# A change to a kernel

A Trainium2 kernel in raw Bass. Each change is traced through the code before it is run; then its result is given, and at the end why.

## The inputs

The reference program's inputs, by name, type and shape:

~~~text
x: float32 [4, 512, 512]
itok_BxS_13_99985: int32 [4, 512]
ctx_2048: float32 [4, 512, 512]
L0_ffn_norm_w: float32 [512]
L0_ffn_gate_w: float32 [32, 512]
L0_ffn_w13: float32 [32, 512, 512]
L0_ffn_w2: float32 [32, 256, 512]
L0_ffn_shared_gate_w: float32 [512, 256]
L0_ffn_shared_up_w: float32 [512, 256]
L0_ffn_shared_down_w: float32 [256, 512]
~~~

## The kernel

This version passes the check below. Parts that the changes do not touch are left out, as marked.

~~~python
from contextlib import ExitStack
import concourse.bass as bass
from concourse import mybir
F32 = mybir.dt.float32
F32R = mybir.dt.float32r
BF16 = mybir.dt.bfloat16
I32 = mybir.dt.int32
U32 = mybir.dt.uint32
ALU = mybir.AluOpType
ACT = mybir.ActivationFunctionType
AX = mybir.AxisListType
P = 128
D = 512
C = D // P
TOKENS = 2048
G = TOKENS // P
E1 = 4
VOCAB = 25000
PER_EXPERT = VOCAB // E1
E2 = 32
K = 4
INNER = 256
CI = INNER // P
CAP = 2 * TOKENS * K // E2
MAX1 = 20
MAX2 = 96
MIN_PAIRS = 8
BACK1 = 7
BACK2 = 3
BACK_ADD = 8
RING = 4
MIN_QUADS = MIN_PAIRS // 2
TILE_BASE = P
STEP_PAIRS1 = MAX1 // 2 + 1
STEP_PAIRS = MAX2 // 2 + 1
STEP_ADDS = (MAX2 + BACK_ADD) // 2 + 1
PAD = P
LN_EPS = 1e-5
RMS_EPS = 1e-6
W_SETS = 3
HL = C + CI
WARM = 24
class Memory:
    pass
class Tile:
    def __init__(self, pair, off):
        self.off = off
        self.n = 2 * pair + off
        self.half = pair + off // 2
        self.par = off % 2
class Slot:
    def __init__(self, quad, off, rel):
        self.rel = rel
        self.n = RING * quad + off
        self.par = off % 2
        self.ring = off % RING
        self.turn = quad + off // RING
def wait(eng, sem, value):
    if isinstance(value, int) and value <= 0:
        return
    eng.wait_ge(sem, value)
def pipeline(eng, pairs, skews, emit, look=lambda pair: None):
    deepest = max(s for _, s in skews)
    first = (deepest + 3) // 2
    for pair in range(first):
        look(pair)
        for b in range(2):
            for part, s in skews:
                if 2 * pair + b - s >= 0:
                    emit(part, Tile(pair, b - s))
    if callable(pairs):
        pairs = pairs()
    with eng.Fori(first, pairs) as pair:
        look(pair)
        for b in range(2):
            for part, s in skews:
                emit(part, Tile(pair, b - s))
    look(pairs)
    for b in range(deepest):
        for part, s in skews:
            if b - s < 0:
                emit(part, Tile(pairs, b - s))
def pipeline4(eng, quads, skews, emit, look=lambda pair: None):
    deepest = max(s for _, s in skews)
    first = (deepest + 2 * RING - 1) // RING
    def body(quad):
        for u in range(RING // 2):
            look(2 * quad + u)
            for b in range(2):
                for part, s in skews:
                    t = Slot(quad, 2 * u + b - s, b - s)
                    if not isinstance(t.n, int) or t.n >= 0:
                        emit(part, t)
    for quad in range(first):
        body(quad)
    with eng.Fori(first, quads) as quad:
        body(quad)
    look(2 * quads)
    for b in range(deepest):
        for part, s in skews:
            if b - s < 0:
                emit(part, Slot(quads, b - s, b - s))
class Chain:
    def __init__(self, eng, sem):
        self.eng, self.sem, self.n = eng, sem, 0
    def __call__(self, ins):
        self.n += 1
        ins.then_inc(self.sem, 1)
        self.eng.wait_ge(self.sem, self.n)
def tensors(nc, m, top):
    sb = m.sb
    m.ident = sb("ident", [P, P], F32, top)
    m.before = sb("before", [P, P], F32, top)
    m.ones = sb("ones", [P, P], F32, top)
    m.ones_b = sb("ones_b", [P, P], BF16, top)
    m.before_b = sb("before_b", [P, P], BF16, top)
    m.iota_row = sb("iota_row", [P, P], F32, top)
    m.part_id = sb("part_id", [P, 1], F32, top)
    m.pad_row = sb("pad_row", [P, 1], F32, top)
    m.minus_half = sb("minus_half", [P, 2], F32, top)
    m.tokcol = sb("tokcol", [P, G], F32, top)
    m.normw = sb("normw", [P, D], F32, top)
    m.ghl = sb("ghl", [P, C, 2 * E2], F32R, top)
    m.gather1 = sb("gather1", [P, MAX1], I32, top)
    m.scatter1 = sb("scatter1", [P, MAX1], I32, top)
    m.tab1 = sb("tab1", [1, 2, STEP_PAIRS1], I32, top)
    m.gather2 = sb("gather2", [P, MAX2 + RING], I32, top)
    m.scatter2 = sb("scatter2", [P, MAX2], I32, top)
    m.weight2 = sb("weight2", [P, MAX2], F32, top)
    m.tab2 = sb("tab2", [1, 4, STEP_ADDS], I32, top)
    m.topw = sb("topw", [P, G, K], F32, top)
    m.last_part = sb("last_part", [P, P], F32, top)
    m.wh_s = sb("wh_s", [P, HL, D], F32R, top)
    m.wl_s = sb("wl_s", [P, HL, D], F32R, top)
    m.both = sb("both", [P, (RING + 1) * D], F32, top)
    m.tokens = m.both[:, 0:RING * D].rearrange("p (b n) -> p b n", b=RING)
def number_of_pairs(eng, entry, most):
    return eng.value_load(entry, min_val=0, max_val=most // 2 - MIN_PAIRS) + MIN_PAIRS
def number_of_quads(eng, entry):
    return eng.value_load(entry, min_val=0, max_val=MAX2 // RING - MIN_QUADS) + MIN_QUADS
def pack(dve, k, packed, entries, back, base, pairs):
    two = entries.rearrange("p (q b) -> p b q", b=2)
    digit = lambda i: two[:, i % 2, i // 2:i // 2 + pairs]
    k(dve.tensor_copy(packed, digit(back)))
    for i in range(back - 1, -1, -1):
        k(dve.scalar_tensor_tensor(out=packed, in0=packed, scalar=float(base), in1=digit(i), op0=ALU.mult, op1=ALU.add))
def looked_up(eng, row, back, base, found):
    def look(pair):
        v = eng.value_load(row[:, bass.ds(pair, 1)], min_val=0, max_val=base ** (back + 1) - 1)
        for i in range(back + 1):
            found[i - back] = (v // base ** i) % base
    return look
def semaphores(nc, stack, prefix, names):
    return {n: stack.enter_context(nc.semaphore(prefix + n)) for n in names}
def three_products(pe, acc, left_hi, left_lo, right_hi, right_lo, start, stop):
    pe.matmul(acc, left_hi, right_hi, start=start, stop=False)
    pe.matmul(acc, left_hi, right_lo, start=False, stop=False)
    return pe.matmul(acc, left_lo, right_hi, start=False, stop=stop)
def keep_busy(pe, m, acc, times):
    for _ in range(times):
        pe.matmul(acc[:, 0:P], m.ones_b[:], m.before_b[:], start=True, stop=True)
def build(nc, m):
    with ExitStack() as top:
        m.sb = lambda name, shape, dt, stack: stack.enter_context(nc.sbuf_tensor(name, shape, dt))
        tensors(nc, m, top)
        m.s = {n: top.enter_context(nc.semaphore(n)) for n in (
            "consts", "chain0", "chain1", "ctx_hi", "ctx_split", "gate_hi", "gate_split", "counted",
            "onehot", "table", "tid_loaded", "norm_loaded", "gate_loaded", "sh_loaded", "sh_hi", "prefix", "zero_pad",
            "ctx_loaded0", "ctx_loaded1", "ctx_loaded2", "ctx_loaded3", "carried", "sh_lo", "listed", "ranked", "counts", "stored",
            "rows0", "rows1", "rows2", "rows3")}
        m.carry = lambda eng: eng.sem_inc(m.s["carried"], 1)
        with ExitStack() as st:
            m.cth = m.sb("cth", [P, E1, C, D], F32R, st)
            m.ctl = m.sb("ctl", [P, E1, C, D], F32R, st)
            context(nc, m)
        with ExitStack() as st:
            m.wh = m.sb("wh", [P, W_SETS, HL, D], F32R, st)
            m.wl = m.sb("wl", [P, W_SETS, HL, D], F32R, st)
            m.raw = m.sb("raw", [P, 2, HL, D], F32, st)
            shared_routing_and_experts(nc, m)
def context(nc, m):
    with ExitStack() as st:
        def sb(name, shape, dt=F32):
            return m.sb(name, shape, dt, st)
        def ps(name, shape):
            return st.enter_context(nc.psum_tensor(name, shape, F32))
        s = semaphores(nc, st, "c_", (
            "gx0", "gx1", "xr", "stat1", "mv1", "var1", "rstd1", "h", "t1",  "t1hi", "t1lo", "g1", "sil", "a",
            "bias1", "t2", "t2hi", "t2lo", "g2", "x1", "stat2", "mv2", "var2", "rstd2", "affine", "x2", "hn", "base",  "hb0", "hb1", "gi", "si"))
        gx, hbs = (s["gx0"], s["gx1"]), (s["hb0"], s["hb1"])
        KEPT = 8
        xg = m.tokens[:, 0:2]
        xr = sb("c_xr", [P, KEPT, D])
        h = sb("c_h", [P, 2, D])
        halves = sb("c_halves", [P, 4, 2, C, P], F32R)
        hth, htl, ath, atl = (halves[:, i] for i in range(4))
        a = sb("c_a", [P, 2, D])
        x1 = sb("c_x1", [P, 2, D])
        x2 = m.tokens[:, 2:4]
        hb = sb("c_hb", [P, 2, 2, D])
        stat = sb("c_stat", [P, 2, 2, 6])
        mv = sb("c_mv", [P, 2, 2, 2])
        rs1 = sb("c_rs1", [P, 2, 3])
        rs2 = sb("c_rs2", [P, 2, 4])
        affine = sb("c_affine", [P, 2, 3])
        gidx = sb("c_gidx", [P, 2], I32)
        sidx = sb("c_sidx", [P, 2], I32)
        ps_t1, ps_t2, ps_z = (ps(n, [P, D]) for n in ("ps_t1", "ps_t2", "ps_z"))
        ps_y = [ps(f"ps_y{i}", [P, D]) for i in range(2)]
        ps_prefix, ps_table = (ps(n, [P, D]) for n in ("ps_prefix", "ps_table"))
        ps_cnt, ps_rank = ps_prefix[:, 0:E1], ps_prefix[:, E1:E1 + G * E1]
        ps_list = ps_table[:, 0:MAX1]
        SHARED = 6
        STATIC = 12
        craw = sb("craw", [P, E1, C, D])
        sraw = sb("sraw", [P, HL, D])
        graw = sb("graw", [P, C, E2])
        zeros = m.both[:, RING * D:]
        tidi = sb("tidi", [P, G], I32)
        tidf = sb("tidf", [P, G])
        M = sb("M1", [P, G, E1], BF16)
        reach = sb("reach1", [P, E1 + 1, G])
        slots = sb("slots1", [P, G, E1])
        row = sb("row1", [P, 8, E1])
        rowi = sb("row1i", [P, E1], I32)
        sel = sb("sel1", [P, 4, G])
        seli = sb("sel1i", [P, 3, G], I32)
        hot = halves[:].rearrange("p i b c n -> p (i b c n)")[:, 0:G * (P + MAX1)].rearrange("p (g n) -> p g n", g=G)
        tabf = sb("tab1f", [P, 3, MAX1])
        cmp = sb("cmp1", [1, MAX1 + 1, E1])
        tbf = sb("tb1f", [1, 2, BACK1 + MAX1 + 1])
        block = st.enter_context(nc.Block())
        def moving(n):
            return not isinstance(n, int) or n >= STATIC
        def piece(n):
            return slice(2 * (n - SHARED), 2 * (n - SHARED) + 2)
        @block.sync
        def _(sp):
            sp.dma_start(tidi[:], m.tid).then_inc(m.s["tid_loaded"], 16)
            for e in range(E1):
                sp.dma_start(craw[:, e], m.ctx_w[e]).then_inc(m.s[f"ctx_loaded{e}"], 16)
                if e == 0:
                    sp.dma_start(graw[:], m.gate_w).then_inc(m.s["gate_loaded"], 16)
            for q in gx:
                sp.wait_ge(q, 16)
            sp.dma_start(m.normw[:], m.norm_w.to_broadcast([P, D])).then_inc(m.s["norm_loaded"], 16)
            sp.dma_start(sraw[:, 0:C, 0:INNER], m.sg.rearrange("(c p) n -> p c n", p=P)).then_inc(m.s["sh_loaded"], 16)
            sp.dma_start(sraw[:, 0:C, INNER:D], m.su.rearrange("(c p) n -> p c n", p=P)).then_inc(m.s["sh_loaded"], 16)
            sp.dma_start(sraw[:, C:HL, :], m.sd.rearrange("(c p) n -> p c n", p=P)).then_inc(m.s["sh_loaded"], 16)
            sp.wait_ge(m.s["consts"], 2)
            sp.dma_start(m.out[TOKENS:TOKENS + PAD, :], zeros).then_inc(m.s["zero_pad"], 16)
            sp.wait_ge(m.s["zero_pad"], 16)
            sp.wait_ge(s["hb0"], 16 * 8)
            sp.wait_ge(s["hb1"], 16 * 8)
            for i in range(RING):
                if i == 2:
                    sp.wait_ge(m.s["stored"], 1)
                sp.dma_start(m.tokens[:, i], m.hb_dram[i * P:(i + 1) * P, 0:D]).then_inc(m.s[f"rows{i}"], 16)
        @block.gpsimd
        def _(pool):
            k = Chain(pool, m.s["chain0"])
            k(nc.gpsimd.memset(m.ones[:], 1.0))
            nc.gpsimd.memset(m.ones_b[:], 1.0)
            nc.gpsimd.affine_select(out=m.ident[:], in_=m.ones[:], compare_op=ALU.is_equal, fill=0.0, base=0,
                                    pattern=[[-1, P]], channel_multiplier=1)
            k(nc.gpsimd.affine_select(out=m.before[:], in_=m.ones[:], compare_op=ALU.is_gt, fill=0.0, base=0,
                                      pattern=[[1, P]], channel_multiplier=-1))
            nc.gpsimd.tensor_copy(m.before_b[:], m.before[:])
            nc.gpsimd.iota(m.iota_row[:], pattern=[[1, P]], base=0, channel_multiplier=0,
                           allow_small_or_imprecise_dtypes=True)
            nc.gpsimd.iota(m.tokcol[:], pattern=[[P, G]], base=1, channel_multiplier=1,
                           allow_small_or_imprecise_dtypes=True)
            nc.gpsimd.iota(m.pad_row[:], pattern=[[0, 1]], base=TOKENS + 1, channel_multiplier=1,
                           allow_small_or_imprecise_dtypes=True).then_inc(m.s["consts"], 1)
            nc.gpsimd.iota(m.part_id[:], pattern=[[0, 1]], base=0, channel_multiplier=1,
                           allow_small_or_imprecise_dtypes=True)
            nc.gpsimd.affine_select(out=m.last_part[:], in_=m.ones[:], compare_op=ALU.is_equal, fill=0.0, base=1 - P,
                                    pattern=[[0, P]], channel_multiplier=1)
            nc.gpsimd.memset(m.minus_half[:], -0.5)
            k(nc.gpsimd.memset(zeros, 0.0))
            pool.sem_inc(m.s["consts"], 1)
            def pairs():
                pool.wait_ge(m.s["listed"], 2)
                return number_of_pairs(pool, m.tab1[0:1, 1, 0:1], MAX1)
            def emit(part, t):
                if part == "gather":
                    wait(pool, s["xr"], t.n - 1)
                    wait(pool, s["h"], t.n - 1)
                    wait(pool, gx[t.par], 16 * t.half)
                    if moving(t.n):
                        pool.wait_ge(s["gi"], t.n - STATIC + 1)
                        rows = gidx[:, t.par:t.par + 1]
                    else:
                        wait(pool, m.s["listed"], 1)
                        rows = m.gather1[:, t.n:t.n + 1]
                    m.carry(pool)
                    pool.indirect_dma_start(xg[:, t.par], None, m.x, bass.IndirectOffsetOnAxis(ap=rows, axis=0)).then_inc(gx[t.par], 16)
                elif part == "rstd1":
                    pool.wait_ge(s["mv1"], t.n + 1)
                    wait(pool, s["h"], t.n - 1)
                    m.carry(pool)
                    nc.gpsimd.tensor_scalar(rs1[:, t.par, 0:1], mv[:, 0, t.par, 1:2], 1.0, LN_EPS, ALU.mult, ALU.add).then_inc(s["var1"], 1)
                    pool.wait_ge(s["var1"], t.n + 1)
                    nc.gpsimd.tensor_tensor(rs1[:, t.par, 1:2], rs1[:, t.par, 0:1], m.minus_half[:, 0:1], ALU.pow).then_inc(s["rstd1"], 1)
                    pool.wait_ge(s["rstd1"], t.n + 1)
                    m.carry(pool)
                    nc.gpsimd.tensor_scalar(rs1[:, t.par, 2:3], mv[:, 0, t.par, 0:1], rs1[:, t.par, 1:2], -1.0,
                                            ALU.mult, ALU.mult).then_inc(s["bias1"], 1)
                elif part == "rstd2":
                    pool.wait_ge(s["mv2"], t.n + 1)
                    wait(pool, s["x2"], t.n - 1)
                    m.carry(pool)
                    var = mv[:, 1, t.par, 1:2]
                    nc.gpsimd.tensor_scalar(rs2[:, t.par, 0:1], var, 1.0, LN_EPS, ALU.mult, ALU.add)
                    nc.gpsimd.tensor_scalar(rs2[:, t.par, 1:2], var, 1.0 + RMS_EPS, RMS_EPS * LN_EPS, ALU.mult, ALU.add).then_inc(s["var2"], 1)
                    pool.wait_ge(s["var2"], t.n + 1)
                    nc.gpsimd.tensor_tensor(rs2[:, t.par, 2:4], rs2[:, t.par, 0:2], m.minus_half[:], ALU.pow).then_inc(s["rstd2"], 1)
                    pool.wait_ge(s["rstd2"], t.n + 1)
                    m.carry(pool)
                    nc.gpsimd.tensor_scalar(affine[:, t.par, 0:1], rs2[:, t.par, 2:3], 1.0, None, ALU.add)
                    nc.gpsimd.tensor_scalar(affine[:, t.par, 1:3], rs2[:, t.par, 2:4], mv[:, 1, t.par, 0:1], -1.0,
                                            ALU.mult, ALU.mult).then_inc(s["affine"], 1)
                elif part == "scatter":
                    wait(pool, hbs[t.par], 16 * t.half)
                    pool.wait_ge(s["si"], t.n + 1)
                    pool.wait_ge(s["hn"], t.n + 1)
                    pool.wait_ge(s["base"], t.n + 1)
                    m.carry(pool)
                    pool.indirect_dma_start(m.hb_dram, bass.IndirectOffsetOnAxis(ap=sidx[:, t.par:t.par + 1], axis=0),
                                            hb[:, t.par].rearrange("p a n -> p (a n)"), None,
                                            bounds_check=TOKENS - 1, oob_is_err=False).then_inc(hbs[t.par], 16)
            pipeline(pool, pairs, [("scatter", 10), ("rstd1", 2), ("rstd2", 7), ("gather", 0)], emit)
            m.carry(pool)
            count = number_of_pairs(pool, m.tab1[0:1, 1, 0:1], MAX1)
            for q in hbs:
                pool.wait_ge(q, 16 * count)
            pool.sem_inc(m.s["stored"], 1)
        @block.tensor
        def _(pe):
            pe.wait_ge(m.s["consts"], 1)
            pe.wait_ge(m.s["counted"], 1)
            for g in range(G):
                mm = pe.matmul(ps_cnt, m.ones_b[:], M[:, g, :], start=(g == 0), stop=(g == G - 1))
            mm.then_inc(m.s["counts"], 1)
            pe.matmul(ps_rank, m.before_b[:], M[:].rearrange("p g e -> p (g e)"), start=True, stop=False, skip_group_check=True)
            for g in range(1, G):
                mm = pe.matmul(ps_rank[:, g * E1:], m.ones_b[:], M[:, 0:G - g].rearrange("p g e -> p (g e)"), start=False,
                               stop=(g == G - 1), skip_group_check=True)
            mm.then_inc(m.s["ranked"], 1)
            for i in range(G):
                pe.wait_ge(m.s["onehot"], i // C + 1)
                mm = pe.matmul(ps_list, hot[:, i, 0:P], hot[:, i, P:P + MAX1], start=(i == 0), stop=(i == G - 1))
            mm.then_inc(m.s["table"], 1)
            pe.wait_ge(m.s["listed"], 2)
            pairs = number_of_pairs(pe, m.tab1[0:1, 1, 0:1], MAX1)
            expert = {}
            def turn(dst, src):
                for c in range(C):
                    mm = pe.transpose(dst[:, c * P:(c + 1) * P], src[:, c * P:(c + 1) * P], m.ident[:])
                return mm
            def product(dst, hi, lo, t):
                e = bass.ds(expert[t.off], 1)
                for c in range(C):
                    mm = three_products(pe, dst[:], hi[:, t.par, c], lo[:, t.par, c], m.cth[:, e, c, :], m.ctl[:, e, c, :],
                                        c == 0, c == C - 1)
                return mm
            def emit(part, t):
                if part == "t1":
                    if isinstance(t.n, int) and t.n <= 1:
                        pe.wait_ge(s["mv1"], 1)
                        keep_busy(pe, m, ps_z, WARM)
                    pe.wait_ge(s["h"], t.n + 1)
                    wait(pe, s["t1lo"], t.n)
                    turn(ps_t1, h[:, t.par]).then_inc(s["t1"], 1)
                elif part == "g1":
                    pe.wait_ge(m.s["ctx_split"], expert[t.off] + 1)
                    pe.wait_ge(s["t1lo"], t.n + 1)
                    wait(pe, s["a"], t.n)
                    product(ps_z, hth, htl, t).then_inc(s["g1"], 1)
                elif part == "t2":
                    pe.wait_ge(s["a"], t.n + 1)
                    wait(pe, s["t2lo"], t.n)
                    turn(ps_t2, a[:, t.par]).then_inc(s["t2"], 1)
                elif part == "g2":
                    pe.wait_ge(s["t2lo"], t.n + 1)
                    wait(pe, s["x1"], t.n - 1)
                    product(ps_y[t.par], ath, atl, t).then_inc(s["g2"], 1)
            pipeline(pe, pairs, [("t1", 3), ("t2", 5), ("g1", 4), ("g2", 6)], emit,
                     looked_up(pe, m.tab1[0:1, 0, :], BACK1, E1, expert))
            pe.wait_ge(m.s["stored"], 1)
            keep_busy(pe, m, ps_z, WARM)
        @block.scalar
        def _(act):
            def high(e):
                act.wait_ge(m.s[f"ctx_loaded{e}"], 16)
                nc.scalar.activation(m.cth[:, e], craw[:, e], ACT.Copy).then_inc(m.s["ctx_hi"], 1)
            act.wait_ge(m.s["consts"], 2)
            nc.scalar.activation(a[:, 0, 0:2], m.minus_half[:], ACT.Silu)
            high(0)
            act.wait_ge(m.s["gate_loaded"], 16)
            nc.scalar.activation(m.ghl[:, :, 0:E2], graw[:], ACT.Copy).then_inc(m.s["gate_hi"], 1)
            high(1)
            high(2)
            act.wait_ge(m.s["listed"], 2)
            pairs = number_of_pairs(act, m.tab1[0:1, 1, 0:1], MAX1)
            def emit(part, t):
                if part == "weights":
                    if isinstance(t.n, int):
                        if t.n == 2:
                            high(3)
                        if SHARED <= t.n < SHARED + HL // 2:
                            wait(act, m.s["sh_loaded"], 48)
                            nc.scalar.activation(m.wh_s[:, piece(t.n)], sraw[:, piece(t.n)], ACT.Copy).then_inc(m.s["sh_hi"], 1)
                elif part == "keep":
                    act.wait_ge(gx[t.par], 16 * (t.half + 1))
                    wait(act, s["x1"], t.n - KEPT + 1)
                    kept = xr[:, bass.ds(t.n % KEPT, 1), :]
                    nc.scalar.activation(kept, xg[:, t.par:t.par + 1, :], ACT.Copy).then_inc(s["xr"], 1)
                elif part == "silu":
                    act.wait_ge(s["g1"], t.n + 1)
                    wait(act, s["t2"], t.n - 1)
                    nc.scalar.activation(a[:, t.par], ps_z[:], ACT.Silu).then_inc(s["sil"], 1)
                elif part == "t1hi":
                    act.wait_ge(s["t1"], t.n + 1)
                    wait(act, s["g1"], t.n - 1)
                    nc.scalar.activation(hth[:, t.par].rearrange("p c n -> p (c n)"), ps_t1[:], ACT.Copy).then_inc(s["t1hi"], 1)
                elif part == "t2hi":
                    act.wait_ge(s["t2"], t.n + 1)
                    wait(act, s["g2"], t.n - 1)
                    nc.scalar.activation(ath[:, t.par].rearrange("p c n -> p (c n)"), ps_t2[:], ACT.Copy).then_inc(s["t2hi"], 1)
                elif part == "h":
                    act.wait_ge(s["bias1"], t.n + 1)
                    act.wait_ge(gx[t.par], 16 * (t.half + 1))
                    wait(act, s["t1"], t.n - 1)
                    nc.scalar.activation(h[:, t.par], xg[:, t.par], ACT.Identity, bias=rs1[:, t.par, 2:3],
                                         scale=rs1[:, t.par, 1:2]).then_inc(s["h"], 1)
                elif part == "x2":
                    act.wait_ge(s["affine"], t.n + 1)
                    wait(act, s["hn"], t.n - 1)
                    nc.scalar.activation(x2[:, t.par], x1[:, t.par], ACT.Identity, bias=affine[:, t.par, 2:3],
                                         scale=rs2[:, t.par, 3:4]).then_inc(s["x2"], 1)
                elif part == "base":
                    act.wait_ge(s["affine"], t.n + 1)
                    wait(act, hbs[t.par], 16 * t.half)
                    nc.scalar.activation(hb[:, t.par, 1], x1[:, t.par], ACT.Identity, bias=affine[:, t.par, 1:2],
                                         scale=affine[:, t.par, 0:1]).then_inc(s["base"], 1)
            pipeline(act, pairs, [("base", 9), ("x2", 8), ("t1hi", 3), ("t2hi", 5), ("keep", 2), ("weights", 0), ("h", 2), ("silu", 4)], emit)
        @block.vector
        def _(dve):
            k = Chain(dve, m.s["chain1"])
            def low(e):
                dve.wait_ge(m.s["ctx_hi"], e + 1)
                dve.tensor_tensor(m.ctl[:, e], craw[:, e], m.cth[:, e].bitcast(F32), ALU.subtract).then_inc(m.s["ctx_split"], 1)
# ... lines 454 to 482 left out
            def column(ap, n):
                return ap.rearrange("p (g o) -> p g o", o=1).to_broadcast([P, ap.shape[1], n])
# ... lines 485 to 511 left out
            pairs = number_of_pairs(dve, m.tab1[0:1, 1, 0:1], MAX1)
            def emit(part, t):
                if part == "third":
                    if isinstance(t.n, int) and t.n == 3:
                        low(2)
                elif part == "weights":
                    if isinstance(t.n, int):
                        if t.n == 4:
                            low(3)
                        if SHARED <= t.n < SHARED + HL // 2:
                            dve.wait_ge(m.s["sh_hi"], t.n - SHARED + 1)
                            dve.tensor_tensor(m.wl_s[:, piece(t.n)], sraw[:, piece(t.n)], m.wh_s[:, piece(t.n)].bitcast(F32),
                                              ALU.subtract).then_inc(m.s["sh_lo"], 1)
                elif part == "stats1":
                    dve.wait_ge(gx[t.par], 16 * (t.half + 1))
                    dve.bn_stats(stat[:, 0, t.par, :], xg[:, t.par]).then_inc(s["stat1"], 1)
                    dve.wait_ge(s["stat1"], t.n + 1)
                    m.carry(dve)
                    dve.bn_aggr(mv[:, 0, t.par, :], stat[:, 0, t.par, :]).then_inc(s["mv1"], 1)
                elif part == "index":
                    if moving(t.n):
                        dve.wait_ge(gx[t.par], 16 * t.half)
                        m.carry(dve)
                        dve.tensor_copy(gidx[:, t.par:t.par + 1], m.gather1[:, bass.ds(t.n, 1)]).then_inc(s["gi"], 1)
                elif part == "rows":
                    wait(dve, hbs[t.par], 16 * t.half)
                    m.carry(dve)
                    dve.tensor_copy(sidx[:, t.par:t.par + 1], m.scatter1[:, bass.ds(t.n, 1)]).then_inc(s["si"], 1)
                elif part == "a":
                    dve.wait_ge(s["sil"], t.n + 1)
                    dve.tensor_tensor(a[:, t.par], a[:, t.par], ps_z[:], ALU.mult).then_inc(s["a"], 1)
                elif part == "t1lo":
                    dve.wait_ge(s["t1hi"], t.n + 1)
                    dve.tensor_tensor(htl[:, t.par].rearrange("p c n -> p (c n)"), ps_t1[:],
                                      hth[:, t.par].rearrange("p c n -> p (c n)").bitcast(F32), ALU.subtract).then_inc(s["t1lo"], 1)
                elif part == "t2lo":
                    dve.wait_ge(s["t2hi"], t.n + 1)
                    dve.tensor_tensor(atl[:, t.par].rearrange("p c n -> p (c n)"), ps_t2[:],
                                      ath[:, t.par].rearrange("p c n -> p (c n)").bitcast(F32), ALU.subtract).then_inc(s["t2lo"], 1)
                elif part == "x1":
                    dve.wait_ge(s["g2"], t.n + 1)
                    dve.wait_ge(s["xr"], t.n + 1)
                    wait(dve, s["base"], t.n - 1)
                    kept = xr[:, bass.ds(t.n % KEPT, 1), :]
                    dve.tensor_tensor(x1[:, t.par:t.par + 1, :], kept, ps_y[t.par][:].rearrange("p (o n) -> p o n", o=1),
                                      ALU.add).then_inc(s["x1"], 1)
                    dve.wait_ge(s["x1"], t.n + 1)
                    dve.bn_stats(stat[:, 1, t.par, :], x1[:, t.par]).then_inc(s["stat2"], 1)
                    dve.wait_ge(s["stat2"], t.n + 1)
                    m.carry(dve)
                    dve.bn_aggr(mv[:, 1, t.par, :], stat[:, 1, t.par, :]).then_inc(s["mv2"], 1)
                elif part == "hn":
                    dve.wait_ge(s["x2"], t.n + 1)
                    if isinstance(t.n, int) and t.n == 0:
                        dve.wait_ge(m.s["norm_loaded"], 16)
                    wait(dve, hbs[t.par], 16 * t.half)
                    dve.tensor_tensor(hb[:, t.par, 0], x2[:, t.par], m.normw[:], ALU.mult).then_inc(s["hn"], 1)
            pipeline(dve, pairs, [("stats1", 2), ("index", 0), ("third", 0), ("x1", 7), ("t1lo", 3), ("t2lo", 5), ("rows", 9), ("hn", 9), ("weights", 0), ("a", 4)], emit)
def hots_of(i):
    done = lambda n: min(G, (3 * n) // 2)
    return range(done(i - 2), done(i - 1)) if i >= 2 else range(0)
def shared_routing_and_experts(nc, m):
    with ExitStack() as st:
        def sb(name, shape, dt=F32):
            return m.sb(name, shape, dt, st)
        def ps(name, shape):
            return st.enter_context(nc.psum_tensor(name, shape, F32))
# ... lines 579 to 583 left out
        LOAN = HL * D // (2 * C * P)
        PIECES = HL // 2
        TILED, TURNED = 12, 14
# ... lines 587 to 603 left out
        M = sb("r_m", [P, G, E2], BF16)
# ... lines 605 to 616 left out
        seli = m.normw[:, 0:3 * G * K].bitcast(I32).rearrange("p (r g k) -> p r g k", r=3, g=G)
        slotval = m.normw[:, 3 * G * K:6 * G * K].rearrange("p (g k v) -> p g k v", g=G, k=K)
        whi = sb("r_whi", [P, G, K], F32R)
        tbf = both[0:1, 0:12 * STEP_ADDS].rearrange("p (r n) -> p r n", r=6)
        e = semaphores(nc, st, "e_", (
            "gx0", "gx1", "gx2", "gx3", "gi", "si", "add0", "add1", "add2", "add3", "t1", "t1hi", "t1lo", "g1", "sil", "a", "t2", "t2hi", "t2lo", "g2",
            "y", "listed", "hi_rows_a", "hi_rows_b", "hi_rows_c", "lo_rows_a", "lo_rows_b", "lo_rows_c"))
        e_gx, e_add = (e["gx0"], e["gx1"], e["gx2"], e["gx3"]), (e["add0"], e["add1"], e["add2"], e["add3"])
        e_xg = xg
        e_y = [ranked, chosen[:, 0:D], chosen[:, D:2 * D], m.normw[:]]
        gidx = sb("e_gidx", [P, RING], I32)
        sidx = sb("e_sidx", [P, RING], I32)
        e_xth, e_xtl = xth[:, 0], xtl[:, 0]
        hn_rows = m.hb_dram.rearrange("t (a n) -> (t a) n", a=2)
        ROWS = {"rows_a": slice(0, 2), "rows_b": slice(2, 4), "rows_c": slice(4, 6)}
        ps_t = [ps(f"sps_t{i}", [P, D]) for i in range(2)]
        ps_gu = [ps(f"sps_gu{i}", [P, D]) for i in range(2)]
        ps_y, ps_table, ps_rank, ps_cols = (ps(n, [P, D]) for n in ("sps_y", "sps_table", "sps_rank", "sps_cols"))
        turned = (ps_t[0], ps_t[1], ps_y, ps_rank)
        logit = [b[:, 0:2 * E2].rearrange("p (j e) -> p j e", j=2) for b in (ps_table, ps_cols)]
        ps_r = ps_table[:, 0:3 * MAX2]
        ps_cnt = ps_cols[:, 0:E2]
        ps_e, ps_first = (ps_cols[0:1, E2 + i * P:E2 + (i + 1) * P] for i in range(2))
        ps_over = ps_cols[:, E2 + 2 * P:E2 + 3 * P]
        ps_last = ps_cols[:, E2 + 3 * P:E2 + 3 * P + MAX2]
        e_t1, e_t2, e_py = (ps_cols, ps_rank), ps_table, ps_t
        block = st.enter_context(nc.Block())
        def halves(q):
            if q >= LOAN:
                return xth[:, q - LOAN], xtl[:, q - LOAN]
            part = slice(q * 2 * C * P, (q + 1) * 2 * C * P)
            return [w[:, W_SETS - 1].rearrange("p r n -> p (r n)")[:, part].rearrange("p (j c n) -> p j c n", j=2, c=C)
                    for w in (m.wh, m.wl)]
        def turned_hi(i):
            return halves(i // 2)[0][:, i % 2]
        def turned_lo(i):
            return halves(i // 2)[1][:, i % 2]
        def piece(n):
            return n // PIECES, slice(2 * (n % PIECES), 2 * (n % PIECES) + 2)
        @block.sync
        def _(sp):
            for i in range(RING, G):
                wait(sp, s["t1"], i - RING + 1)
                sp.dma_start(xg[:, i % RING], m.hb_dram[i * P:(i + 1) * P, 0:D]).then_inc(gx[i % RING], 16)
            for x in range(2):
                sp.dma_start(m.raw[:, x], m.experts_w[x]).then_inc(raw[x], 16)
            for i in range(RING):
                rows = slice(i * TOKENS // RING, (i + 1) * TOKENS // RING)
                sp.dma_start(m.out[rows, :], m.hb_dram[rows, D:2 * D]).then_inc(s["base"], 16)
            sp.wait_ge(s["w_lo"], PIECES)
            sp.dma_start(m.raw[:, 0], m.experts_w[2]).then_inc(raw[0], 16)
            sp.wait_ge(s["base"], 16 * RING)
            sp.wait_ge(s["w_lo"], 2 * PIECES)
            def load(n, par):
                ex = bass.ds(n, 1)
                sp.dma_start(m.raw[:, par], m.experts_w[ex].rearrange("o p r n -> p (o r) n")).then_inc(raw[par], 16)
            load(W_SETS, 1)
            sp.wait_ge(e["lo_rows_c"], W_SETS)
            load(W_SETS + 1, 0)
            with sp.Fori(2, E2 // 2 - 1) as q:
                sp.wait_ge(e["lo_rows_c"], 2 * q)
                load(2 * q + 1, 1)
                sp.wait_ge(e["lo_rows_c"], 2 * q + 1)
                load(2 * q + 2, 0)
            sp.wait_ge(e["lo_rows_c"], E2 - 2)
            load(E2 - 1, 1)
            sp.wait_ge(raw[0], 16 * (E2 // 2))
            sp.wait_ge(raw[1], 16 * (E2 // 2))
        @block.gpsimd
        def _(pool):
            pool.wait_ge(s["base"], 16 * RING)
            def first_rows(n):
                pool.indirect_dma_start(e_xg[:, n], None, hn_rows, bass.IndirectOffsetOnAxis(ap=m.gather2[:, n:n + 1], axis=0)
                                        ).then_inc(e_gx[n], 16)
            for i in range(G):
                pool.wait_ge(s["y"], i + 1)
                wait(pool, sums[i % 2], 16 * (i // 2))
                pool.dma_start(m.out[i * P:(i + 1) * P, :], y[:, i % 2], accum_op=ALU.add).then_inc(sums[i % 2], 16)
                if i == G - 3:
                    pool.wait_ge(e["listed"], 1)
                    first_rows(0)
                    first_rows(1)
            for n in range(2):
                pool.wait_ge(sums[n], 16 * (G // 2))
                first_rows(2 + n)
            quads = number_of_quads(pool, m.tab2[0:1, 2, 0:1])
            first = {}
            def look(pair, rel=-BACK_ADD):
                v = pool.value_load(m.tab2[0:1, 3, bass.ds(pair, 1)], min_val=RING * TILE_BASE + RING, max_val=TILE_BASE * TILE_BASE - 1)
                first[rel], first[rel + 1] = v % TILE_BASE, v // TILE_BASE
            def emit(part, t):
                if part == "gather":
                    if isinstance(t.n, int) and t.n < RING:
                        return
                    wait(pool, e["t1"], t.n - RING + 1)
                    pool.wait_ge(e["gi"], t.n - RING + 1)
                    m.carry(pool)
                    pool.indirect_dma_start(e_xg[:, t.ring], None, hn_rows, bass.IndirectOffsetOnAxis(ap=gidx[:, t.ring:t.ring + 1], axis=0)
                                            ).then_inc(e_gx[t.ring], 16)
                elif part == "add":
                    pool.wait_ge(e["si"], t.n + 1)
                    pool.wait_ge(e["y"], t.n + 1)
                    if isinstance(t.n, int):
                        for q in range(t.n):
                            pool.wait_ge(e_add[q % RING], 16 * (q // RING + 1))
                    else:
                        if t.rel > 1 - BACK_ADD and t.par == 0:
                            look(2 * quads + (t.rel + BACK_ADD) // 2, t.rel)
                        for q in range(RING):
                            pool.wait_ge(e_add[q], 16 * ((first[t.rel] + (RING - 1 - q)) // RING))
                    m.carry(pool)
                    pool.indirect_dma_start(m.out, bass.IndirectOffsetOnAxis(ap=sidx[:, t.ring:t.ring + 1], axis=0), e_y[t.ring], None,
                                            compute_op=ALU.add).then_inc(e_add[t.ring], 16)
            pipeline4(pool, quads, [("gather", 0), ("add", BACK_ADD)], emit, look)
            for q in e_add:
                pool.wait_ge(q, 16 * quads)
            m.carry(pool)
        @block.tensor
        def _(pe):
            def turn(dst, src, n):
                for c in range(n):
                    mm = pe.transpose(dst[:, c * P:(c + 1) * P], src[:, c * P:(c + 1) * P], m.ident[:])
                return mm
            def logits(q):
                pe.wait_ge(s["t1lo"], 2 * q + 2)
                wait(pe, s["lrow"], q - 1)
                hi, lo = halves(q)
                acc = ps_gu[q % 2][0:E2, 0:2 * P].rearrange("p (j n) -> p j n", j=2)
                for c in range(C):
                    mm = three_products(pe, acc, m.ghl[:, c, 0:E2], m.ghl[:, c, E2:], hi[:, :, c], lo[:, :, c], c == 0, c == C - 1)
                mm.then_inc(s["logits"], 1)
            def back(q):
                pe.wait_ge(s["lrow"], q + 1)
                wait(pe, s["shifted"], q - 1)
                for j in range(2):
                    mm = pe.transpose(logit[q % 2][:, j], lraw[:, q % 2, j * P:(j + 1) * P], m.ident[0:E2, 0:E2])
                mm.then_inc(s["back"], 1)
            for q in range(G // 2):
                for i in (2 * q, 2 * q + 1):
                    pe.wait_ge(gx[i % RING], 16 * (i // RING + 1))
                    wait(pe, s["t1lo"], i - RING + 1)
                    turn(turned[i % RING], xg[:, i % RING], C).then_inc(s["t1"], 1)
                if q >= 1:
                    logits(q - 1)
                if q >= 2:
                    back(q - 2)
            logits(G // 2 - 1)
            back(G // 2 - 2)
            back(G // 2 - 1)
            def g1(i):
                wait(pe, s["a"], i - 1)
                for c in range(C):
                    mm = three_products(pe, ps_gu[i % 2][:], turned_hi(i)[:, c], turned_lo(i)[:, c], m.wh_s[:, c], m.wl_s[:, c],
                                        c == 0, c == C - 1)
                mm.then_inc(s["g1"], 1)
            def t2(i):
                pe.wait_ge(s["a"], i + 1)
                wait(pe, s["t2lo"], i - 1)
                turn(ps_t[i % 2], a[:, i % 2], CI).then_inc(s["t2"], 1)
            def g2(i):
                pe.wait_ge(s["t2lo"], i + 1)
                wait(pe, s["y"], i)
                for c in range(CI):
                    mm = three_products(pe, ps_y[:], ath[:, i % 2, c], atl[:, i % 2, c], m.wh_s[:, C + c], m.wl_s[:, C + c],
                                        c == 0, c == CI - 1)
                mm.then_inc(s["g2"], 1)
            def table(g):
                for i in range(K):
                    pe.wait_ge(s["hot"], g * K + i + 1)
                    pe.matmul(ps_r, hot[:, g % 2 * K + i, 0:P], hot[:, g % 2 * K + i, P:], start=(g == 0 and i == 0),
                              stop=(g == G - 1 and i == K - 1)).then_inc(s["table"], 1)
            g1(0)
            g1(1)
            pe.wait_ge(s["marked"], 1)
            for g in range(G):
                mm = pe.matmul(ps_cnt, m.ones_b[:], M[:, g, :], start=(g == 0), stop=(g == G - 1))
            mm.then_inc(s["counted"], 1)
            pe.matmul(ps_rank[:], m.before_b[:], M[:].rearrange("p g e -> p (g e)"), start=True, stop=False, skip_group_check=True)
            for g in range(1, G):
                mm = pe.matmul(ps_rank[:, g * E2:], m.ones_b[:], M[:, 0:G - g].rearrange("p g e -> p (g e)"), start=False,
                               stop=(g == G - 1), skip_group_check=True)
            mm.then_inc(s["ranked"], 1)
            t2(0)
            for i in range(2, G + 2):
                if i < G:
                    g1(i)
                if i <= G:
                    t2(i - 1)
                for g in hots_of(i - 2):
                    table(g)
                if i == TILED:
                    pe.wait_ge(s["tile_col"], 1)
                    pe.matmul(ps_e, cols[:, 0:1], m.ident[:], start=True, stop=True)
                    pe.matmul(ps_first, cols[:, 1:2], m.ident[:], start=True, stop=True)
                    pe.matmul(ps_over, over_col, m.ident[:], start=True, stop=True).then_inc(s["tile_row"], 1)
                if i == TURNED + 1:
                    pe.wait_ge(s["slots"], 1)
                    pe.matmul(ps_last, m.last_part[:], tabf[:, 1, :], start=True, stop=True).then_inc(s["last_row"], 1)
                g2(i - 2)
            pe.wait_ge(e["listed"], 1)
            pe.wait_ge(s["w_lo"], 2 * PIECES)
            keep_busy(pe, m, e_t1[0], WARM)
            quads = number_of_quads(pe, m.tab2[0:1, 2, 0:1])
            expert = {}
            def emit(part, t):
                if part == "t1":
                    pe.wait_ge(e_gx[t.ring], 16 * (t.turn + 1))
                    wait(pe, e["t1lo"], t.n - 1)
                    turn(e_t1[t.par], e_xg[:, t.ring], C).then_inc(e["t1"], 1)
                elif part == "g1":
                    w = bass.ds(expert[t.rel] % W_SETS, 1)
                    pe.wait_ge(e["lo_rows_b"], expert[t.rel] + 1)
                    pe.wait_ge(e["t1lo"], t.n + 1)
                    wait(pe, e["a"], t.n - 1)
                    for c in range(C):
                        mm = three_products(pe, ps_gu[t.par][:], e_xth[:, t.par, c], e_xtl[:, t.par, c], m.wh[:, w, c, :], m.wl[:, w, c, :],
                                            c == 0, c == C - 1)
                    mm.then_inc(e["g1"], 1)
                elif part == "t2":
                    pe.wait_ge(e["a"], t.n + 1)
                    wait(pe, e["t2lo"], t.n)
                    turn(e_t2, a[:, t.par], CI).then_inc(e["t2"], 1)
                elif part == "g2":
                    w = bass.ds(expert[t.rel] % W_SETS, 1)
                    pe.wait_ge(e["lo_rows_c"], expert[t.rel] + 1)
                    pe.wait_ge(e["t2lo"], t.n + 1)
                    wait(pe, e["y"], t.n - 1)
                    for c in range(CI):
                        mm = three_products(pe, e_py[t.par][:], ath[:, t.par, c], atl[:, t.par, c], m.wh[:, w, C + c, :],
                                            m.wl[:, w, C + c, :], c == 0, c == CI - 1)
                    mm.then_inc(e["g2"], 1)
            pipeline4(pe, quads, [("t1", 0), ("g1", 1), ("t2", 2), ("g2", 3)], emit, looked_up(pe, m.tab2[0:1, 0, :], BACK2, E2, expert))
        @block.scalar
        def _(act):
# ... lines 851 to 883 left out
            act.wait_ge(e["listed"], 1)
            quads = number_of_quads(act, m.tab2[0:1, 2, 0:1])
            for part in ROWS:
                act.sem_inc(e["hi_" + part], W_SETS - 1)
            split = {}
            def emit(part, t):
                if part == "silu":
                    act.wait_ge(e["g1"], t.n + 1)
                    wait(act, e["t2"], t.n - 1)
                    nc.scalar.activation(a[:, t.par], ps_gu[t.par][:, 0:INNER], ACT.Silu).then_inc(e["sil"], 1)
                elif part == "t1hi":
                    act.wait_ge(e["t1"], t.n + 1)
                    wait(act, e["g1"], t.n - 1)
                    nc.scalar.activation(e_xth[:, t.par].rearrange("p c n -> p (c n)"), e_t1[t.par][:], ACT.Copy).then_inc(e["t1hi"], 1)
                elif part == "t2hi":
                    act.wait_ge(e["t2"], t.n + 1)
                    wait(act, e["g2"], t.n - 1)
                    nc.scalar.activation(ath[:, t.par].rearrange("p c n -> p (c n)"), e_t2[:, 0:INNER], ACT.Copy).then_inc(e["t2hi"], 1)
                elif part == "y":
                    act.wait_ge(e["g2"], t.n + 1)
                    wait(act, e_add[t.ring], 16 * t.turn)
                    nc.scalar.activation(e_y[t.ring], e_py[t.par][:], ACT.Copy, scale=m.weight2[:, bass.ds(t.n, 1)]).then_inc(e["y"], 1)
                elif part == "third":
                    if isinstance(t.n, int) and t.n < len(ROWS):
                        third = list(ROWS)[t.n]
                        act.wait_ge(raw[0], 32)
                        nc.scalar.activation(m.wh[:, W_SETS - 1, ROWS[third], :], m.raw[:, 0, ROWS[third], :], ACT.Copy
                                             ).then_inc(e["hi_" + third], 1)
                elif part in ROWS:
                    x = split[t.rel]
                    with act.If(x > 0):
                        act.wait_ge(raw[0], 16 * (x // 2 + 1))
                        act.wait_ge(raw[1], 16 * ((x + 1) // 2))
                        wait(act, e["g2" if part == "rows_c" else "g1"], t.n)
                        nc.scalar.activation(m.wh[:, bass.ds(x % W_SETS, 1), ROWS[part], :], m.raw[:, bass.ds(x % 2, 1), ROWS[part], :],
                                             ACT.Copy).then_inc(e["hi_" + part], 1)
            pipeline4(act, quads, [("y", 4), ("t1hi", 0), ("rows_c", 3), ("rows_a", 1), ("silu", 1), ("t2hi", 2), ("rows_b", 2), ("third", 0)], emit,
                     looked_up(act, m.tab2[0:1, 1, :], BACK2, E2, split))
        @block.vector
        def _(dve):
            k_ = Chain(dve, s["chain"])
            def over_tokens(ap):
                return ap.to_broadcast([P, G, E2])
# ... lines 927 to 950 left out
            def low_a(i):
                dve.wait_ge(s["sil"], i + 1)
                dve.tensor_tensor(a[:, i % 2], a[:, i % 2], ps_gu[i % 2][:, INNER:D], ALU.mult).then_inc(s["a"], 1)
            def t2lo(i):
                dve.wait_ge(s["t2hi"], i + 1)
                dve.tensor_tensor(atl[:, i % 2].rearrange("p c n -> p (c n)"), ps_t[i % 2][:, 0:INNER],
                                  ath[:, i % 2].rearrange("p c n -> p (c n)").bitcast(F32), ALU.subtract).then_inc(s["t2lo"], 1)
            def low_piece(n):
                x, rows = piece(n)
                dve.wait_ge(s["w_hi"], n + 1)
                dve.tensor_tensor(m.wl[:, x, rows], m.raw[:, x, rows], m.wh[:, x, rows].bitcast(F32), ALU.subtract).then_inc(s["w_lo"], 1)
# ... lines 962 to 1014 left out
            for i in range(2, TURNED):
# ... lines 1016 to 1021 left out
                if i == TILED - 3:
                    k_(dve.tensor_scalar(some[:, 0, :], row[:, 4, :], float(BACK2), m.part_id[:, 0:1], ALU.add, ALU.is_le))
                    dve.tensor_reduce(cols[:, 0:1], some[:, 0, :], AX.X, ALU.add)
                    dve.tensor_scalar(some[:, 1, :], row[:, 4, :], float(BACK_ADD), m.part_id[:, 0:1], ALU.add, ALU.is_le)
                    k_(dve.tensor_scalar(row[:, 6, :], row[:, 5, :], float(CAP // P), None, ALU.add))
                    dve.tensor_tensor(some[:, 1, :], some[:, 1, :], row[:, 4, :], ALU.mult)
# ... lines 1028 to 1034 left out
                if i == TILED:
# ... lines 1036 to 1048 left out
                    k_(dve.tensor_copy(m.tab2[:, 0:2, 0:STEP_PAIRS], tbf[:, 2:4, 0:STEP_PAIRS]))
                    pair = tbf[:, 4, :].rearrange("p (q b) -> p b q", b=2)
                    k_(dve.scalar_tensor_tensor(out=tbf[:, 5, 0:STEP_ADDS], in0=pair[:, 1], scalar=float(TILE_BASE), in1=pair[:, 0],
                                                op0=ALU.mult, op1=ALU.add))
                    k_(dve.tensor_copy(m.tab2[:, 3, :], tbf[:, 5, 0:STEP_ADDS]))
# ... lines 1054 to 1076 left out
            t2lo(G - 1)
            quads = number_of_quads(dve, m.tab2[0:1, 2, 0:1])
            for part in ROWS:
                dve.sem_inc(e["lo_" + part], W_SETS - 1)
            split = {}
            def emit(part, t):
                if part == "index":
                    wait(dve, e_gx[t.ring], 16 * t.turn)
                    m.carry(dve)
                    dve.tensor_copy(gidx[:, t.ring:t.ring + 1], m.gather2[:, bass.ds(t.n, 1)]).then_inc(e["gi"], 1)
                elif part == "rows":
                    wait(dve, e_add[t.ring], 16 * t.turn)
                    m.carry(dve)
                    dve.tensor_copy(sidx[:, t.ring:t.ring + 1], m.scatter2[:, bass.ds(t.n, 1)]).then_inc(e["si"], 1)
                elif part == "a":
                    dve.wait_ge(e["sil"], t.n + 1)
                    dve.tensor_tensor(a[:, t.par], a[:, t.par], ps_gu[t.par][:, INNER:D], ALU.mult).then_inc(e["a"], 1)
                elif part == "t1lo":
                    dve.wait_ge(e["t1hi"], t.n + 1)
                    dve.tensor_tensor(e_xtl[:, t.par].rearrange("p c n -> p (c n)"), e_t1[t.par][:],
                                      e_xth[:, t.par].rearrange("p c n -> p (c n)").bitcast(F32), ALU.subtract).then_inc(e["t1lo"], 1)
                elif part == "t2lo":
                    dve.wait_ge(e["t2hi"], t.n + 1)
                    dve.tensor_tensor(atl[:, t.par].rearrange("p c n -> p (c n)"), e_t2[:, 0:INNER],
                                      ath[:, t.par].rearrange("p c n -> p (c n)").bitcast(F32), ALU.subtract).then_inc(e["t2lo"], 1)
                elif part == "third":
                    if isinstance(t.n, int) and t.n < len(ROWS):
                        third = list(ROWS)[t.n]
                        dve.wait_ge(e["hi_" + third], W_SETS)
                        dve.tensor_tensor(m.wl[:, W_SETS - 1, ROWS[third], :], m.raw[:, 0, ROWS[third], :],
                                          m.wh[:, W_SETS - 1, ROWS[third], :].bitcast(F32), ALU.subtract).then_inc(e["lo_" + third], 1)
                elif part in ROWS:
                    x = split[t.rel]
                    w = bass.ds(x % W_SETS, 1)
                    with dve.If(x > 0):
                        dve.wait_ge(e["hi_" + part], x + 1)
                        dve.tensor_tensor(m.wl[:, w, ROWS[part], :], m.raw[:, bass.ds(x % 2, 1), ROWS[part], :],
                                          m.wh[:, w, ROWS[part], :].bitcast(F32), ALU.subtract).then_inc(e["lo_" + part], 1)
            pipeline4(dve, quads, [("index", -RING), ("t1lo", 0), ("rows", 4), ("rows_c", 3), ("rows_a", 1), ("a", 1), ("t2lo", 2), ("rows_b", 2), ("third", 0)], emit,
                     looked_up(dve, m.tab2[0:1, 1, :], BACK2, E2, split))
def kernel(x, itok_BxS_13_99985, ctx_2048, L0_ffn_norm_w, L0_ffn_gate_w, L0_ffn_w13, L0_ffn_w2,
# ... lines 1118 to 1128 left out
    given = {n: nc.dram_tensor(n, a.shape, mybir.dt.from_np(a.dtype), kind="ExternalInput").ap() for n, a in arrays.items()}
# ... lines 1130 to 1134 left out
    m.out = nc.dram_tensor("out", (TOKENS + PAD, D), F32, kind="ExternalOutput").ap()
    m.hb_dram = nc.dram_tensor("hb_dram", (TOKENS, 2 * D), F32, kind="Internal").ap()
# ... lines 1137 to 1140 left out
~~~

## The check

Each version is built for the chip and then run in the instruction-level simulator with its race detector on. The run must end, and the outputs must be finite and agree with the reference within bounds. A version can fail by a data race, a semaphore race, a deadlock, NaN or inf, wrong values, a read of memory that it has not written, or a refusal by the build. The simulator fills memory that was never written with NaN and refuses most reads of bytes that still belong to an earlier tile.

## Change 1, to the kernel above

~~~diff
--- before.py
+++ after.py
@@ -80,7 +80,7 @@
         for part, s in skews:
             if b - s < 0:
                 emit(part, Tile(pairs, b - s))
-def pipeline4(eng, quads, skews, emit, look=lambda pair: None):
+def pipeline4(eng, quads, skews, emit, look=lambda pair: None, look_at_end=None):
     deepest = max(s for _, s in skews)
     first = (deepest + 2 * RING - 1) // RING
     def body(quad):
@@ -95,7 +95,7 @@
         body(quad)
     with eng.Fori(first, quads) as quad:
         body(quad)
-    look(2 * quads)
+    (look_at_end or look)(2 * quads)
     for b in range(deepest):
         for part, s in skews:
             if b - s < 0:
@@ -250,11 +250,8 @@
             sp.wait_ge(m.s["consts"], 2)
             sp.dma_start(m.out[TOKENS:TOKENS + PAD, :], zeros).then_inc(m.s["zero_pad"], 16)
             sp.wait_ge(m.s["zero_pad"], 16)
-            sp.wait_ge(s["hb0"], 16 * 8)
-            sp.wait_ge(s["hb1"], 16 * 8)
+            sp.wait_ge(m.s["stored"], 1)
             for i in range(RING):
-                if i == 2:
-                    sp.wait_ge(m.s["stored"], 1)
                 sp.dma_start(m.tokens[:, i], m.hb_dram[i * P:(i + 1) * P, 0:D]).then_inc(m.s[f"rows{i}"], 16)
         @block.gpsimd
         def _(pool):
@@ -704,6 +701,9 @@
             def look(pair, rel=-BACK_ADD):
                 v = pool.value_load(m.tab2[0:1, 3, bass.ds(pair, 1)], min_val=RING * TILE_BASE + RING, max_val=TILE_BASE * TILE_BASE - 1)
                 first[rel], first[rel + 1] = v % TILE_BASE, v // TILE_BASE
+            def look_at_end(pair):
+                for i in range(BACK_ADD // 2):
+                    look(pair + i, 2 * i - BACK_ADD)
             def emit(part, t):
                 if part == "gather":
                     if isinstance(t.n, int) and t.n < RING:
@@ -720,14 +720,12 @@
                         for q in range(t.n):
                             pool.wait_ge(e_add[q % RING], 16 * (q // RING + 1))
                     else:
-                        if t.rel > 1 - BACK_ADD and t.par == 0:
-                            look(2 * quads + (t.rel + BACK_ADD) // 2, t.rel)
-                        for q in range(RING):
+                        for q in [(t.ring + i) % RING for i in range(RING)]:
                             pool.wait_ge(e_add[q], 16 * ((first[t.rel] + (RING - 1 - q)) // RING))
                     m.carry(pool)
                     pool.indirect_dma_start(m.out, bass.IndirectOffsetOnAxis(ap=sidx[:, t.ring:t.ring + 1], axis=0), e_y[t.ring], None,
                                             compute_op=ALU.add).then_inc(e_add[t.ring], 16)
-            pipeline4(pool, quads, [("gather", 0), ("add", BACK_ADD)], emit, look)
+            pipeline4(pool, quads, [("gather", 0), ("add", BACK_ADD)], emit, look, look_at_end)
             for q in e_add:
                 pool.wait_ge(q, 16 * quads)
             m.carry(pool)
~~~

### Trace

1. The diff, hunk by hunk.
- Hunk 1: `pipeline4` gains the argument `look_at_end=None`.
- Hunk 2: the look before the drain becomes `(look_at_end or look)(2 * quads)`.
- Hunk 3: the sync engine in `context` loses the waits on `s["hb0"]` and `s["hb1"]` at 128. `sp.wait_ge(m.s["stored"], 1)` moves ahead of all four loads of `m.hb_dram` into `m.tokens[:, i]` (semaphores `rows0` to `rows3`).
- Hunk 4: a new `look_at_end` on GpSimd calls `look` four times. It reads `m.tab2[0:1, 3, :]` and fills `first`.
- Hunk 5: the lookup inside the drain's "add" is removed. The four waits on `e_add[q]` start at `t.ring`. The GpSimd `pipeline4` call passes `look_at_end`.

2. Hunks 1 and 2, other callers. The tensor, scalar and vector calls pass no sixth argument, so `look_at_end or look` yields `look`. Their streams are unchanged.

3. Hunk 3, `m.hb_dram`. Are the rows written before the loads? The writer is the "scatter" DMA, `.then_inc(hbs[t.par], 16)`. There are 2·count tiles, count per parity. GpSimd runs `pool.wait_ge(q, 16 * count)` for both semaphores, then `pool.sem_inc(m.s["stored"], 1)`. With the smallest count, 8, that is 128 each. With the largest, 10, it is 160. The Trainium skill, page "DMA: Bandwidth & Descriptors", states that the full increment means the data has landed, and warns about two DMAs in flight on one semaphore. Each scatter first runs `wait(pool, hbs[t.par], 16 * t.half)`, so one is in flight per semaphore. `number_of_pairs` adds `MIN_PAIRS` = 8, so `stored` implies both removed waits.

4. Hunk 3, destinations. `m.tokens[:, 0:2]` is `xg` and `m.tokens[:, 2:4]` is `x2`. Could a load overwrite a slot still being read? Take the last tile n of a parity.
- The scatter of n waits `s["hn"]` ≥ n+1 and `s["base"]` ≥ n+1.
- "hn" is the reader of `x2`, and its increment sits on the `tensor_tensor` itself, so slots 2 and 3 are free.
- "base" waits `affine`, which follows `mv2`, then `x1`. "x1" waits `s["xr"]` ≥ n+1, raised by "keep", a reader of `xg`.
- "x1" also waits `g2`, which follows `t2lo`, `t2`, `a`, `sil`, `g1`, `t1lo`, `t1`, `h`. "h" reads `xg` and waits `bias1`, which follows `mv1` and the `bn_stats` of `xg`.
- The gathers into `xg` are awaited by those readers through `gx`.
All readers of slots 0 and 1 therefore precede `stored`.

5. Hunk 3, cycle and semaphore. Does anything ahead of `stored` need `rows0` or `rows1`? The printed `context` code holds no wait on them, and `stored` depends only on the scatters. The vector lines 454 to 482 and 485 to 511 are left out. `stored` has one increment, and waits at value 1 by the sync and tensor engines, so only that increment can meet them.

6. Hunk 4, indices. On GpSimd deepest = 8 and first = (8 + 8 − 1) // 4 = 3. The drain runs b = 0..7. "gather" has s = 0, so b − s ≥ 0 and it is skipped. "add" has rel = −8..−1.
- Old code: `look(2 * quads)` gave rel −8, −7. Then `t.rel > -7 and t.par == 0` held for rel −6, −4, −2, at indices 2·quads + 1, + 2, + 3.
- New code: i = 0 is `look(2q, -8)`, i = 1 is `look(2q+1, -6)`, i = 2 is `look(2q+2, -4)`, i = 3 is `look(2q+3, -2)`.
Indices and keys match, and each call fills rel and rel+1, so keys −8..−1 all exist before the drain.

7. Hunk 4, bounds and writer. `number_of_quads` tops out at 96 // 4 = 24, so the largest index is 51. STEP_ADDS = (96 + 8) // 2 + 1 = 53. The smallest case, quads = 4, reads 8..11. The row is written whole by `k_(dve.tensor_copy(m.tab2[:, 3, :], tbf[:, 5, 0:STEP_ADDS]))`. GpSimd passed `pool.wait_ge(e["listed"], 1)` at i = 13 of the earlier loop. Is the read now too early? The increment of `e["listed"]` is in left-out lines. The same row is already read by `look(0)` at the head of the pipeline, before the new reads, with no printed writer in between. The moved reads stay after that point.

8. Hunk 5, the removed block. It held one `look` and no wait. Inside the `Fori` body, `Slot(quad, 2u+b-8, b-8)` has rel −8 or −7 only, so `t.rel > -7` never held there. In the three static quads, adds have n = 0..3 as integers and take the other branch. The loop body loses nothing.

9. Hunk 5, the rotated waits. `t.ring = off % RING` is a Python integer: off −8 gives 0, −7 gives 1, −6 gives 2, −5 gives 3, and −1 gives 3. The list for ring 2 is [2, 3, 0, 1], a permutation of 0..3. The target depends on q and `first[t.rel]` only. For `first` = 6 it is 16·(9//4) = 32 for q = 0, 32 for q = 1, 16·(7//4) = 16 for q = 2, 16 for q = 3. That counts tiles 0..5 by ring, in any order of waiting. All four waits precede `m.carry(pool)` and the accumulating DMA, and the `e_add` counts only rise. The Trainium skill's DMA page says an accumulating DMA must follow the semaphore of an earlier access to the same bytes. That ordering is the same conjunction as before.

10. Hunk 5, which increments meet the first wait. For tile n the first wait is now on ring n % 4, whose latest DMA is tile n − 4. Could two DMAs share `e_add[t.ring]` in flight? The lines `pool.wait_ge(e["y"], t.n + 1)` and `pool.wait_ge(e["si"], t.n + 1)` come first. "y" waits `wait(act, e_add[t.ring], 16 * t.turn)`, so tile n − 4 has finished. On the own ring the wait is already met. For another ring q, the single DMA in flight moves the count between multiples of 16, and the targets are multiples of 16. Its next DMA issues later on this same queue. Rotation changes neither fact.

11. Registers. Four `value_load` results are now taken back to back, with `v % TILE_BASE` and `v // TILE_BASE` each. The old dictionary also kept all eight keys by the end of the drain, but the later three loads came after earlier uses. Up to four loaded values now live together, and eight derived ones. The Trainium skill does not say how many sequencer registers exist. The tensor engine's `looked_up` with BACK1 = 7 holds eight derived values in one dictionary, which suggests that scale is tolerable but proves nothing. This stays a small open risk at build time.

12. Weighing. Hunk 3 replaces two waits with a stronger one. Hunks 4 and 5 read the same table entries and wait for the same counts. No fault follows from the printed lines. The riskiest access is the load into `m.tokens[:, 0]` and `m.tokens[:, 1]` without the `hb0` and `hb1` waits, closed by `sp.wait_ge(m.s["stored"], 1)` behind `pool.wait_ge(q, 16 * count)`. The residual risk is a build refusal over registers, then a complaint from the detector about the rotated waits. The forecast is a pass.

Verdict before the run: it passes the check (chance of passing: 88 in 100).

### Result

The version passed the check. It also gave the right result on a Trainium2 chip.

## Why change 1 passed

A near version produced NaN or inf:

~~~text
NonfiniteError: hb_dram has 60928 nan elements, 92.96875%
~~~

From that version to this one:

~~~diff
--- before.py
+++ after.py
@@ -81,5 +81,5 @@
             if b - s < 0:
                 emit(part, Tile(pairs, b - s))
-def pipeline4(eng, quads, skews, emit, look=lambda pair: None):
+def pipeline4(eng, quads, skews, emit, look=lambda pair: None, look_at_end=None):
     deepest = max(s for _, s in skews)
     first = (deepest + 2 * RING - 1) // RING
@@ -96,5 +96,5 @@
     with eng.Fori(first, quads) as quad:
         body(quad)
-    look(2 * quads)
+    (look_at_end or look)(2 * quads)
     for b in range(deepest):
         for part, s in skews:
@@ -251,9 +251,6 @@
             sp.dma_start(m.out[TOKENS:TOKENS + PAD, :], zeros).then_inc(m.s["zero_pad"], 16)
             sp.wait_ge(m.s["zero_pad"], 16)
-            sp.wait_ge(s["hb0"], 16 * 1)
-            sp.wait_ge(s["hb1"], 16 * 1)
+            sp.wait_ge(m.s["stored"], 1)
             for i in range(RING):
-                if i == 2:
-                    sp.wait_ge(m.s["stored"], 1)
                 sp.dma_start(m.tokens[:, i], m.hb_dram[i * P:(i + 1) * P, 0:D]).then_inc(m.s[f"rows{i}"], 16)
         @block.gpsimd
@@ -705,4 +702,7 @@
                 v = pool.value_load(m.tab2[0:1, 3, bass.ds(pair, 1)], min_val=RING * TILE_BASE + RING, max_val=TILE_BASE * TILE_BASE - 1)
                 first[rel], first[rel + 1] = v % TILE_BASE, v // TILE_BASE
+            def look_at_end(pair):
+                for i in range(BACK_ADD // 2):
+                    look(pair + i, 2 * i - BACK_ADD)
             def emit(part, t):
                 if part == "gather":
@@ -721,12 +721,10 @@
                             pool.wait_ge(e_add[q % RING], 16 * (q // RING + 1))
                     else:
-                        if t.rel > 1 - BACK_ADD and t.par == 0:
-                            look(2 * quads + (t.rel + BACK_ADD) // 2, t.rel)
-                        for q in range(RING):
+                        for q in [(t.ring + i) % RING for i in range(RING)]:
                             pool.wait_ge(e_add[q], 16 * ((first[t.rel] + (RING - 1 - q)) // RING))
                     m.carry(pool)
                     pool.indirect_dma_start(m.out, bass.IndirectOffsetOnAxis(ap=sidx[:, t.ring:t.ring + 1], axis=0), e_y[t.ring], None,
                                             compute_op=ALU.add).then_inc(e_add[t.ring], 16)
-            pipeline4(pool, quads, [("gather", 0), ("add", BACK_ADD)], emit, look)
+            pipeline4(pool, quads, [("gather", 0), ("add", BACK_ADD)], emit, look, look_at_end)
             for q in e_add:
                 pool.wait_ge(q, 16 * quads)
~~~

The exposed access is the sync engine's load `m.hb_dram[i * P:(i + 1) * P, 0:D]`, whose rows are written by the indirect "scatter" DMAs. It now sits behind `sp.wait_ge(m.s["stored"], 1)`, and GpSimd raises `stored` only after `pool.wait_ge(q, 16 * count)` on both `hbs` semaphores, so every scatter has landed. The rule is in the Trainium skill, page "DMA: Bandwidth & Descriptors": a DMA that reads what an earlier DMA wrote must be issued after the writer's full completion count.

The near version waited only for `s["hb0"]` and `s["hb1"]` at `16 * 1`, one scatter of each parity, before the loads i = 0 and i = 1. The message fits one such load: 60928 is 92.96875% of 65536 = 128 × 512 elements, so 119 rows were unwritten and 9 written. It is likely i = 0 or i = 1; the message does not say which. On a chip those loads would likely fetch stale bytes (not run).

In the kernel before the change, those two loads sat behind the waits at `16 * 8`, sixteen tiles of at most twenty. That version passes the check, but whether sixteen tiles always cover rows 0 to 255 depends on `m.scatter1`, filled in left-out lines. The wait on `stored` covers every tile whatever the count.

The trace in hindsight. Step 3 decided it, by following `stored` back to `pool.wait_ge(q, 16 * count)`; step 4 closed the destination slots. Step 3 assumed that the scatters cover all rows read, which depends on `m.scatter1`, filled in left-out lines. Step 5 rested on left-out vector lines, step 7 on the left-out increment of `e["listed"]`, and step 10's "already met" on table values for `first` that are not printed. Step 11 was a guess about registers. The result settles that doubt, since the build accepted the four consecutive `value_load` calls, and the race detector raised nothing on the rotated waits.

To carry over. When the wait ahead of a load from a DRAM tensor filled by indirect scatters is changed, check that the new wait follows the full completion count of every scatter that can write the rows being read.
